# A change to a kernel

A Trainium2 kernel in raw Bass. Each change is traced through the code before it is run; then its result is given, and at the end why.

## The inputs

From the reference program:

~~~python
kernel_name = 'mk_seq_postln_d1_jaxref_r8_8e675a'
~~~

The reference program's inputs, by name, type and shape:

~~~text
L0_attn_x: float32 [4, 512, 256]
L0_attn_Wq: float32 [256, 256]
L0_attn_bq: float32 [256]
L0_attn_Wk: float32 [256, 256]
L0_attn_bk: float32 [256]
L0_attn_Wv: float32 [256, 256]
L0_attn_bv: float32 [256]
L0_attn_Wo: float32 [256, 256]
L0_attn_bo: float32 [256]
L0_ffn_w_gate: float32 [256, 8]
L0_ffn_w_gate_up: float32 [8, 256, 256]
L0_ffn_w_down: float32 [8, 128, 256]
L0_ffn_w_sh_gate_up: float32 [256, 1024]
L0_ffn_w_sh_down: float32 [512, 256]
~~~

## The kernel

This version passes the check below. Parts that the changes do not touch are left out, as marked.

~~~python
from contextlib import ExitStack
import numpy as np
import concourse.bass as bass
from concourse import mybir
F32 = mybir.dt.float32
F32R = mybir.dt.float32r
BF16 = mybir.dt.bfloat16
I32 = mybir.dt.int32
U32 = mybir.dt.uint32
ALU = mybir.AluOpType
ACT = mybir.ActivationFunctionType
AX = mybir.AxisListType
P = 128
NB, SEQ, D = 4, 512, 256
KD = D // P
NH, DH = 16, 16
HB = P // DH
NE, TOPK, IM, IS = 8, 2, 128, 512
CS = IS // P
TB = SEQ // P
T = NB * TB
TOK = NB * SEQ
NT = -(-((TOK * TOPK + NE * (P - 1)) // P) // 4) * 4
REG = TOK + P
SPARE = NE * REG
EPS_ATT, EPS_LN = 1e-6, 1e-5
AW = KD * 2 * D + KD * D + KD * D
WKV, WQ, WO = 0, KD * 2 * D, KD * 2 * D + KD * D
SH_GU = 0
SH_DN = SH_GU + KD * 2 * IS
EX = SH_DN + CS * D
EX_W = KD * 2 * IM + D
FW = EX + NE * EX_W
CHUNK = 512
NCH = FW // CHUNK
TAG = 2
HEAT = 12
DT = D + TAG
UNIT = 2
EARLY_B = 2
AHEAD = 2
RING = 4
WORDS = NT // RING + 1
WORD_TILES = RING + 2
NTW = (WORDS + 1) * RING
E_BITS = (NE - 1).bit_length()
C_ID, C_BLK = 0, P
C_HEAD = C_BLK + P
C_DEC = C_HEAD + HB
C_EPS = C_DEC + TB
C_IOTA = C_EPS + TB
C_TRI = C_IOTA + NE
C_TILE = C_TRI + P
C_TOK = C_TILE + NTW
C_FILL = C_TOK + T
NC_ = C_FILL + TAG
def build(nc, xT, x, watt, batt, bq, wffn, wgate, consts, out):
    x_scat = nc.dram_tensor("x_slots", [SPARE + P, DT], F32).ap()
    y_scat = nc.dram_tensor("y_pairs", [2 * TOK, D], F32).ap()
    ctx = ExitStack()
    with ctx:
        def sb(name, shape, dt=F32):
            return ctx.enter_context(nc.sbuf_tensor(name, shape, dt))
        def sem(name):
            return ctx.enter_context(nc.semaphore(name))
# ... lines 66 to 69 left out
        one_f = sb("one_f", [P, P], F32R)
        b_row = sb("b_row", [P, 3 * D], F32R)
        bq_sb = sb("bq_sb", [P, KD])
        wg_sb = sb("wg_sb", [P, KD, NE])
# ... lines 74 to 88 left out
        o_sb = sb("o_sb", [P, TB, DT])
        ot_hi = sb("ot_hi", [P, KD, SEQ], F32R)
        ot_lo = sb("ot_lo", [P, KD, SEQ], F32R)
        x1_t = sb("x1_t", [P, KD, SEQ])
        x1t_hi = sb("x1t_hi", [P, NB, KD, SEQ], F32R)
# ... lines 94 to 119 left out
        te_f = sb("te_f", [P, NTW])
        dst = sb("dst", [P, NT], U32)
        te_w = sb("te_w", [1, WORDS])
        te_i = sb("te_i", [1, WORDS], I32)
        b_raw = k_sb[:, 0:3, :].rearrange("p a d -> p (a d)")
        fill = sb("fill", [P, DT])
        sg, hf = xt_raw[:, 0], xt_raw[:, 1]
        hh_hi = xt_hi[:, :, :, :].rearrange("p a k n -> p (a k) n")
        hh_lo = xt_lo[:, :, :, :].rearrange("p a k n -> p (a k) n")
        def hh(b):
            if b % 2 == 0:
                return hh_hi, hh_lo
            return tuple(w[:, :].rearrange("p (c n) -> p c n", c=CS) for w in (wa_hi, wa_lo))
        xg = o_sb
        ey = x1_t[:, :, :].rearrange("p k (a n) -> p (k a) n", a=2)
        xe_hi, xe_lo = (o[:, 0, :].rearrange("p (a k n) -> p a k n", a=2, k=KD) for o in (ot_hi, ot_lo))
        he_hi, he_lo = (o[:, 1, 0:2 * IM].rearrange("p (a n) -> p a n", a=2) for o in (ot_hi, ot_lo))
        eg = q_t[:, 0, 0:2 * IM].rearrange("p (a n) -> p a n", a=2)
        eh = q_t[:, 1, 0:2 * IM].rearrange("p (a n) -> p a n", a=2)
        def homes(o):
            return o.rearrange("p (n i j d) -> p n i j d", n=1, i=UNIT, j=TOPK, d=D)
        free = [homes(k_sb[:, :, :].rearrange("p t d -> p (t d)")),
                homes(v_sb[:, :, :, :].rearrange("p t k n -> p (t k n)")[:, 0:TB * D]),
                homes(stage[:, :, :].rearrange("p a n -> p (a n)")),
                homes(x1_t[:, :, :].rearrange("p k n -> p (k n)")),
                homes(q_t[:, :, :].rearrange("p k n -> p (k n)")),
                homes(o_sb[:, :, :].rearrange("p t d -> p (t d)")[:, 0:TB * D])]
        n_pair = len(free)
        pair = [free[n % n_pair][:, 0] for n in range(T // UNIT)]
        ident = cst[:, C_ID:C_ID + P]
        blk = cst[:, C_BLK:C_BLK + P]
        headm = cst[:, C_HEAD:C_HEAD + HB]
        bank = [ctx.enter_context(nc.psum_tensor(f"bank{i}", [P, 512], F32)) for i in range(8)]
        lg_bank = bank[7][:, 0:TB * NE]
        def sum_bank(b, h):
            return bank[(4, 7)[h]] if b == NB - 1 else bank[5 + h]
        first_bank = [bank[n] for n in (0, 1, 4, 5)]
        def x1t_bank(b, m):
            return bank[(4, 6)[m]] if b == NB - 1 else bank[2 + m]
        names = """
            heat_ready b_cleared ones_ready bf_ready bias_in bias_ready cst_in small_in
            watt_in0 watt_in0b watt_in1 watt_in2 kvw_split qw_split ow_split
            xt_half_in xt_in0 xt_in1 xhi_half_out xlo_half_out xhi_ready xlo_first xlo_ready
            res_in0 res_in1 res_in2 res_in3 stage_in0 stage_in1 wf_split fill_made spare_in
            kv_mm kv_out q_mm q_out kvp_mm kvm_out num_mm o_out ot_mm ot_hi_out ot_lo_out
            y_mm r_out st_out mom_out nw_out nw_last_out x1_out
            x1t_mm x1f_out x1hi_out x1lo_out lg_mm lg_out
            hot_out gap_out exp_out wtop_out tags_out rank_mm base_out slots_out te_out rows_out pads_out pads_in
            scattered0 scattered1 scattered2 scattered3
            sgu_mm sg_out sh_out shh_out shl_out sdn_mm sres_out
            dst_out xt_e_mm xe_hi_out xe_lo_out egu_mm eg_out eh_out
            eht_mm he_hi_out he_lo_out ey_mm ey_out
            wy_out ysum_out add_out acc_out bn_out ln_out ln_last_out fin_out fin_last_out stored
            dve_chain pool_chain""".split()
        S = {n: sem(n) for n in names}
# ... lines 175 to 179 left out
        def rstd(g, link, h):
            va, y, m = nw[:, h, 0, :], nw[:, h, 1, :], nw[:, h, 3, :]
            link(g.tensor_scalar(va, mv[:, h, :, 1], EPS_LN, None, ALU.add),
                 g.tensor_scalar(m, mv[:, h, :, 0], -1.0, None, ALU.mult))
            link(g.tensor_tensor(y, va, power[:, h, :], ALU.pow))
            return g.tensor_tensor(m, m, y, ALU.mult)
        block = ctx.enter_context(nc.Block())
        @block.sync
        def _(sp):
            def load_xt(b):
                sp.dma_start(xt_raw[:, b % 2], xT[b].rearrange("p (k n) -> p k n", k=KD)).then_inc(xt_in[b % 2], 16)
            def load_res(b):
                sp.dma_start(x1[:, b * TB:(b + 1) * TB, 0:D], x[b].rearrange("(t p) d -> p t d", p=P)
                             ).then_inc(S[f"res_in{b}"], 16)
# ... lines 194 to 204 left out
            def load_chunk(i):
                if i >= 2:
                    sp.wait_ge(S["wf_split"], 2 * (i - 1))
                sp.dma_start(stage[:, i % 2, :], wffn[:, i * CHUNK:(i + 1) * CHUNK]).then_inc(stage_in[i % 2], 16)
# ... lines 209 to 228 left out
            for e in range(NE):
                pad = sp.value_load(pad_row[0:1, e:e + 1], min_val=0, max_val=SPARE - P)
                sp.dma_start(x_scat[bass.ds(pad, P), :], fill[:, :]).then_inc(S["pads_in"], 16)
            for b in range(NB):
                sp.wait_ge(S[f"scattered{b}"], 16 * TOPK * TB)
# ... lines 234 to 236 left out
            def load_tile(j, u):
                if j >= RING:
                    sp.wait_ge(S["xe_lo_out"], j - RING + 1)
                row = sp.value_load(row_i[0:1, RING - 1 + j:RING + j], min_val=0, max_val=SPARE)
                sp.dma_start(xg[:, u, :], x_scat[bass.ds(row, P), :]).then_inc(xg_in[u], 16)
            for j in range(NT):
                load_tile(j, j % RING)
            for u in range(RING):
                sp.wait_ge(ey_st[u], 16 * (NT // RING))
            for n in range(T // UNIT):
                if n >= n_pair:
# ... lines 248 to 262 left out
        def _(pe):
            mm = nc.tensor.matmul
            def split3(o, w_hi, w_lo, m_hi, m_lo, start, stop, **more):
                mm(o, w_hi, m_hi, start=start, stop=False, **more)
                mm(o, w_hi, m_lo, start=False, stop=False, **more)
                return mm(o, w_lo, m_hi, start=False, stop=stop, **more)
            def proj_kv(b, t):
# ... lines 270 to 277 left out
                for k in range(KD):
                    c = slice(t * P, (t + 1) * P)
                    w = slice(WKV + k * 2 * D, WKV + (k + 1) * 2 * D)
                    split3(o, xt_hi[:, b % 2, k, c], xt_lo[:, b % 2, k, c], wa_hi[:, w], wa_lo[:, w], k == 0, False)
                mm(o, one_f[:, :], b_row[:, 0:2 * D], start=False, stop=True).then_inc(S["kv_mm"], 1)
            def proj_q(b, ms=range(KD)):
                if b == 0:
# ... lines 285 to 296 left out
            def k_t_v(b):
                pe.wait_ge(S["kv_out"], TB * (b + 1))
                if b >= 1:
                    pe.wait_ge(S["ot_hi_out"], KD * (b - 1) + 1)
                    pe.wait_ge(S["ot_lo_out"], KD * (b - 1) + 1)
                for m in range(KD):
                    o = bank[4][:, m * (P + 1):(m + 1) * (P + 1)]
                    for t in range(TB):
                        last = mm(o, k_sb[:, t, m * P:(m + 1) * P], v_sb[:, t, m, :],
                                  start=(t == 0), stop=(t == TB - 1))
                last.then_inc(S["kvp_mm"], 1)
# ... lines 308 to 320 left out
            def o_transposed(b):
                if b >= 1:
                    pe.wait_ge(S["ot_lo_out"], KD * b)
                if b >= 2:
                    pe.wait_ge(S["lg_out"], b - 1)
                    pe.wait_ge(S["base_out"], b - 1)
                for t in range(TB):
                    pe.wait_ge(S["o_out"], TB * b + t + 1)
                    for m in range(KD):
                        last = nc.tensor.transpose(bank[(4, 7)[m]][:, t * P:(t + 1) * P],
                                                   o_sb[:, t, m * P:(m + 1) * P], ident)
                last.then_inc(S["ot_mm"], 1)
# ... lines 333 to 347 left out
            def x1_transposed(b):
                pe.wait_ge(S["x1_out"], TB * (b + 1))
                if b < NB - 2:
                    pe.wait_ge(S["q_out"], KD * (b + 3))
                for t in range(TB):
                    for m in range(KD):
                        last = nc.tensor.transpose(x1t_bank(b, m)[:, t * P:(t + 1) * P],
                                                   x1[:, b * TB + t, m * P:(m + 1) * P], ident)
                last.then_inc(S["x1t_mm"], 1)
            def router(b):
                pe.wait_ge(S["x1f_out"], KD * (b + 1))
                pe.wait_ge(S["ot_lo_out"], KD * min(b + 2, NB))
                if b >= 1:
                    pe.wait_ge(S["lg_out"], b)
                for t in range(TB):
                    for k in range(KD):
                        last = mm(lg_bank[:, t * NE:(t + 1) * NE], x1_t[:, k, t * P:(t + 1) * P], wg_sb[:, k, :],
                                  start=(k == 0), stop=(k == KD - 1))
                last.then_inc(S["lg_mm"], 1)
            def ranks(b):
                pe.wait_ge(S["hot_out"], b + 1)
                if b >= 2:
                    pe.wait_ge(S["r_out"], T)
                    pe.wait_ge(S["base_out"], b)
                o = bank[4 if b < 2 else 5][:, 0:(TB + 1) * NE]
                h = hot_m[:, b * TB * NE:(b + 1) * TB * NE]
                mm(o[:, 0:TB * NE], tri[:, :], h, start=True, stop=False, skip_group_check=True)
                for s in range(1, TB + 1):
                    last = mm(o[:, s * NE:], ones[:, :], h[:, 0:(TB + 1 - s) * NE], start=False, stop=(s == TB),
                              skip_group_check=True)
                last.then_inc(S["rank_mm"], 1)
            def shared_gu(b, c, part=None):
                i = b * CS + c
                if c == 0:
                    pe.wait_ge(S["x1hi_out"], KD * (b + 1))
                    pe.wait_ge(S["x1lo_out"], KD * (b + 1))
                if i >= 2:
                    pe.wait_ge(S["sh_out"], i - 1)
                for g in range(2) if part is None else (part,):
                    o = bank[2 * (i % 2) + g][:, :]
                    for k in range(KD):
                        w = slice(SH_GU + k * 2 * IS + g * IS + c * P, SH_GU + k * 2 * IS + g * IS + (c + 1) * P)
                        last = split3(o, wf_hi[:, w], wf_lo[:, w], x1t_hi[:, b, k, :], x1t_lo[:, b, k, :],
                                      k == 0, k == KD - 1)
                if part != 0:
                    last.then_inc(S["sgu_mm"], 1)
            def shared_dn(b, h):
                pe.wait_ge(S["shh_out"], CS * (b + 1))
                pe.wait_ge(S["shl_out"], CS * (b + 1))
                if b in (1, 2):
                    pe.wait_ge(S["sres_out"], 2 * (b - 1) + h + 1)
                m_hi, m_lo = hh(b)
                for t in (2 * h, 2 * h + 1):
# ... lines 401 to 407 left out
            def first_kv():
                def product(t, k):
                    mm(first_bank[t][:, :], xt_raw[:, 0, k, t * P:(t + 1) * P],
                       wa_raw[:, WKV + k * 2 * D:WKV + (k + 1) * 2 * D], start=(k == 0), stop=False)
                def bias(t):
                    mm(first_bank[t][:, :], one_f[:, :], b_row[:, 0:2 * D], start=False, stop=True
                       ).then_inc(S["kv_mm"], 1)
                pe.wait_ge(S["xt_half_in"], 16)
# ... lines 416 to 485 left out
            shared_gu(1, 2)
            ranks(NB - 1)
            shared_gu(1, 3)
            pe.wait_ge(S["base_out"], NB)
            shared_dn(0, 0)
            shared_dn(0, 1)
            shared_gu(2, 0)
            shared_dn(1, 0)
            shared_dn(1, 1)
            shared_gu(2, 1)
            def e_transposed(j, u, rounds):
                pe.wait_ge(xg_in[u], 16 * rounds)
                o = bank[(4, 7)[u % 2]]
                for k in range(KD):
                    last = nc.tensor.transpose(o[:, k * P:(k + 1) * P], xg[:, u, k * P:(k + 1) * P], ident)
                last.then_inc(S["xt_e_mm"], 1)
            def experts_of(q):
                word = pe.value_load(te_i[0:1, bass.ds(q, 1)], min_val=0, max_val=(1 << (E_BITS * WORD_TILES)) - 1)
                return [(word >> (E_BITS * n)) & (NE - 1) for n in range(WORD_TILES)]
            ex_hi, ex_lo = (o[:, EX:].rearrange("p (e n) -> p e n", e=NE) for o in (wf_hi, wf_lo))
            def e_gate_up(j, u, e):
                pe.wait_ge(S["xe_lo_out"], j + 1)
                o = bank[u % 2][:, 0:2 * IM]
                for k in range(KD):
                    n = slice(k * 2 * IM, (k + 1) * 2 * IM)
                    last = split3(o, xe_hi[:, u % 2, k, :], xe_lo[:, u % 2, k, :], ex_hi[:, bass.ds(e, 1), n],
                                  ex_lo[:, bass.ds(e, 1), n], k == 0, k == KD - 1)
                last.then_inc(S["egu_mm"], 1)
            def e_h_transposed(j, u):
                pe.wait_ge(S["eh_out"], j + 1)
                nc.tensor.transpose(bank[2 + u % 2][:, 0:P], eh[:, u % 2, :], ident).then_inc(S["eht_mm"], 1)
            def e_down(j, u, e):
                pe.wait_ge(S["he_lo_out"], j + 1)
                split3(bank[5 + u % 2][:, 0:D], he_hi[:, u % 2, :], he_lo[:, u % 2, :],
                       ex_hi[:, bass.ds(e, 1), KD * 2 * IM:], ex_lo[:, bass.ds(e, 1), KD * 2 * IM:],
                       True, True).then_inc(S["ey_mm"], 1)
            pe.wait_ge(S["te_out"], 1)
            pe.wait_ge(S["wf_split"], 2 * NCH)
            expert0, expert1, expert2 = experts_of(0)[RING - 1:]
            e_transposed(0, 0, 1)
            e_transposed(1, 1, 1)
            pe.wait_ge(S["sh_out"], EARLY_B * CS + AHEAD)
            e_gate_up(0, 0, expert0)
            e_transposed(2, 2, 1)
            e_gate_up(1, 1, expert1)
            e_h_transposed(0, 0)
            e_transposed(3, 3, 1)
            e_gate_up(2, 2, expert2)
            e_h_transposed(1, 1)
            pe.wait_ge(S["sres_out"], EARLY_B * 2)
            e_down(0, 0, expert0)
            for i in range(NT // RING - 1):
                experts = experts_of(i + 1)
                for v in range(RING):
                    s = i * RING + (v + 2)
                    e_transposed(s + 2, v, i + 2)
                    e_gate_up(s + 1, (v + 3) % RING, experts[v + 2])
                    e_h_transposed(s, (v + 2) % RING)
                    e_down(s - 1, (v + 1) % RING, experts[v])
            experts = experts_of(WORDS - 1)
            for s in range(NT - 2, NT + 1):
                if s + 1 < NT:
                    e_gate_up(s + 1, (s + 1) % RING, experts[s - NT + RING])
                if s < NT:
                    e_h_transposed(s, s % RING)
                e_down(s - 1, (s - 1) % RING, experts[s - NT + 2])
            pe.wait_ge(S["he_lo_out"], NT)
            for c in range(AHEAD, CS):
                shared_gu(2, c)
            for c in range(CS - 1):
                shared_gu(3, c)
            pe.wait_ge(S["ey_out"], NT)
            shared_dn(2, 0)
            shared_gu(3, CS - 1)
# ... lines 560 to 563 left out
        def _(act):
            copy, activation = nc.scalar.copy, nc.scalar.activation
            HS = SEQ // 2
            def load_half(h, into):
                act.dma_start(xt_raw[:, 0, :, h * HS:(h + 1) * HS],
                              xT[0].rearrange("p (k n) -> p k n", k=KD)[:, :, h * HS:(h + 1) * HS]).then_inc(into, 16)
# ... lines 570 to 575 left out
            def split_x_hi(b):
                act.wait_ge(xt_in[b % 2], 16 * (b // 2 + 1))
                if b >= 2:
                    act.wait_ge(S["q_mm"], KD * (b - 1))
                for k in range(KD):
                    last = copy(xt_hi[:, b % 2, k, :], xt_raw[:, b % 2, k, :])
                last.then_inc(S["xhi_ready"], 1)
            def kv_out(b, t):
                act.wait_ge(S["kv_mm"], b * TB + t + 1)
                if b >= 1 and t == 0:
                    act.wait_ge(S["kvp_mm"], b)
                o = first_bank[t] if b == 0 else bank[t % 2]
                activation(k_sb[:, t, :], o[:, 0:D], ACT.Relu, scale=cst[:, C_DEC + t:C_DEC + t + 1])
                copy(v_sb[:, t, :, 0:P], o[:, D:2 * D].rearrange("p (k n) -> p k n", k=KD)).then_inc(S["kv_out"], 1)
            def q_out(b, ms=range(KD)):
                for m in ms:
                    act.wait_ge(S["q_mm"], KD * b + m + 1)
                    if b >= 1:
                        act.wait_ge(S["num_mm"], TB * b)
                    activation(q_t[:, m, :], bank[2 + m][:, :], ACT.Relu, bias=bq_sb[:, m:m + 1]).then_inc(S["q_out"], 1)
            def ot_hi_out(b):
                act.wait_ge(S["ot_mm"], b + 1)
                if b >= 1:
                    act.wait_ge(S["y_mm"], TB * b)
                for m in range(KD):
                    copy(ot_hi[:, m, :], bank[(4, 7)[m]][:, :]).then_inc(S["ot_hi_out"], 1)
            def x1_apply(b):
                if b == NB - 1:
                    act.wait_ge(S["nw_last_out"], 1)
                else:
                    act.wait_ge(S["nw_out"], b + 1)
                for t in range(TB):
                    r = x1[:, b * TB + t, 0:D]
                    activation(r, r, ACT.Identity, scale=nw[:, b, 1, t:t + 1], bias=nw[:, b, 3, t:t + 1]
                               ).then_inc(S["x1_out"], 1)
            def x1f_out(b):
                act.wait_ge(S["x1t_mm"], b + 1)
                if b >= 1:
                    act.wait_ge(S["lg_mm"], b)
                    act.wait_ge(S["x1lo_out"], KD * b)
                for m in range(KD):
                    copy(x1_t[:, m, :], x1t_bank(b, m)[:, :]).then_inc(S["x1f_out"], 1)
                act.wait_ge(S["x1f_out"], KD * (b + 1))
                for m in range(KD):
                    copy(x1t_hi[:, b, m, :], x1_t[:, m, :]).then_inc(S["x1hi_out"], 1)
            def shared_sg(b, c):
                i = b * CS + c
                act.wait_ge(S["sgu_mm"], i + 1)
                if i >= 2:
                    act.wait_ge(S["sh_out"], i - 1)
                activation(sg[:, i % 2, :], bank[2 * (i % 2)][:, :], ACT.Silu).then_inc(S["sg_out"], 1)
            def shared_hh(b, c):
                i = b * CS + c
                act.wait_ge(S["sh_out"], i + 1)
                if c == 0 and b == 1:
                    act.wait_ge(S["y_mm"], T)
                if c == 0 and b >= 2:
                    act.wait_ge(S["sdn_mm"], 2 * (b - 1))
                copy(hh(b)[0][:, c, :], hf[:, i % 2, :]).then_inc(S["shh_out"], 1)
            for h, (loaded, done) in enumerate(((S["xt_half_in"], S["xhi_half_out"]), (xt_in[0], S["xhi_ready"]))):
                n = slice(h * SEQ // 2, (h + 1) * SEQ // 2)
                act.wait_ge(loaded, 16)
                copy(xt_hi[:, 0, :, n], xt_raw[:, 0, :, n]).then_inc(done, 1)
            act.wait_ge(S["cst_in"], 16)
            kv_out(0, 0)
# ... lines 641 to 678 left out
            shared_hh(1, 0)
            for c in range(1, CS):
                shared_sg(1, c)
                shared_hh(1, c)
            act.wait_ge(S["gap_out"], 1)
            activation(wtmp[:, 1, :], wtmp[:, 0, :], ACT.Exp).then_inc(S["exp_out"], 1)
            activation(warm[:, 1:2], warm[:, 0:1], ACT.Silu)
            for c in range(AHEAD):
                shared_sg(2, c)
                shared_hh(2, c)
            def e_x_hi(j, u):
                act.wait_ge(S["xt_e_mm"], j + 1)
                copy(xe_hi[:, u % 2, :, :], bank[(4, 7)[u % 2]][:, 0:KD * P].rearrange("p (k n) -> p k n", k=KD)
                     ).then_inc(S["xe_hi_out"], 1)
            def e_silu(j, u):
                act.wait_ge(S["egu_mm"], j + 1)
                activation(eg[:, u % 2, :], bank[u % 2][:, 0:IM], ACT.Silu).then_inc(S["eg_out"], 1)
            def e_h_hi(j, u):
                act.wait_ge(S["eht_mm"], j + 1)
                copy(he_hi[:, u % 2, :], bank[2 + u % 2][:, 0:P]).then_inc(S["he_hi_out"], 1)
            def e_y(j, u, rounds):
                act.wait_ge(S["ey_mm"], j + 1)
                if rounds is not None:
                    act.wait_ge(ey_st[u], 16 * rounds)
                copy(ey[:, u, :], bank[5 + u % 2][:, 0:D]).then_inc(S["ey_out"], 1)
            act.wait_ge(S["y_mm"], T)
            act.wait_ge(S["lg_mm"], NB)
            act.wait_ge(S["num_mm"], T)
            e_x_hi(0, 0)
            e_x_hi(1, 1)
            e_silu(0, 0)
            e_x_hi(2, 2)
            e_silu(1, 1)
            e_h_hi(0, 0)
            e_x_hi(3, 3)
            e_silu(2, 2)
            e_h_hi(1, 1)
            act.wait_ge(S["x1lo_out"], KD * NB)
            e_y(0, 0, None)
            for s in range(2, 2 + RING - 1):
                e_x_hi(s + 2, (s + 2) % RING)
                e_silu(s + 1, (s + 1) % RING)
                e_h_hi(s, s % RING)
                e_y(s - 1, s - 1, None)
            with act.Fori(0, NT // RING - 2) as i:
                for v in range(RING):
                    s = i * RING + (v + RING + 1)
                    e_x_hi(s + 2, (v + 3) % RING)
                    e_silu(s + 1, (v + 2) % RING)
                    e_h_hi(s, (v + 1) % RING)
                    e_y(s - 1, v, i + 1)
            for s in range(NT - 3, NT + 1):
                if s + 2 < NT:
                    e_x_hi(s + 2, (s + 2) % RING)
                if s + 1 < NT:
                    e_silu(s + 1, (s + 1) % RING)
                if s < NT:
                    e_h_hi(s, s % RING)
                e_y(s - 1, (s - 1) % RING, (s - 1) // RING)
            def apply_norm(b, t):
                act.wait_ge(S["ln_out"], b + 1)
                r = x1[:, b * TB + t, 0:D]
                activation(r, r, ACT.Identity, scale=nw[:, b, 1, t:t + 1], bias=nw[:, b, 3, t:t + 1]
                           ).then_inc(S["fin_out"], 1)
            def weigh(n):
                act.wait_ge(pair_in[n], 16)
                act.wait_ge(S["wtop_out"], 1)
                for i in range(n * UNIT, (n + 1) * UNIT):
                    for j in range(TOPK):
                        y = pair[n][:, i % UNIT, j, :]
                        activation(y, y, ACT.Identity, scale=w_top[:, j, i:i + 1]).then_inc(S["wy_out"], 1)
# ... lines 750 to 769 left out
        def _(dve):
            v = nc.vector
            chain = [0]
            def link(*instructions):
                for ins in instructions:
                    chain[0] += 1
                    ins.then_inc(S["dve_chain"], 1)
                dve.wait_ge(S["dve_chain"], chain[0])
            def split_w(at, n):
                raw = wa_raw[:, at:at + n]
                link(v.tensor_copy(wa_hi[:, at:at + n], raw))
                return v.tensor_tensor(wa_lo[:, at:at + n], raw, wa_hi[:, at:at + n].bitcast(F32), ALU.subtract)
            v.memset(heat[:, :], 0.0).then_inc(S["heat_ready"], 1)
            v.memset(warm[:, :], 0.0).then_inc(S["b_cleared"], 1)
# ... lines 784 to 789 left out
            def split_first_x_lo(h, made, done):
                dve.wait_ge(made, 1)
                n = slice(h * SEQ // 2, (h + 1) * SEQ // 2)
                v.tensor_tensor(xt_lo[:, 0, :, n], xt_raw[:, 0, :, n], xt_hi[:, 0, :, n].bitcast(F32), ALU.subtract
                                ).then_inc(done, 1)
            split_first_x_lo(0, S["xhi_half_out"], S["xlo_half_out"])
            dve.wait_ge(S["bias_in"], 32)
            link(v.tensor_copy(b_row[:, :], b_raw[:, :]))
            v.tensor_tensor(b_row[32:33, :], b_raw[32:33, :], b_row[32:33, :].bitcast(F32), ALU.subtract
                            ).then_inc(S["bias_ready"], 1)
            dve.wait_ge(S["watt_in1"], 16)
# ... lines 801 to 814 left out
            def kvm_out(b):
                dve.wait_ge(S["kvp_mm"], b + 1)
                if b >= 1:
                    dve.wait_ge(S["num_mm"], TB * b)
                o = bank[4][:, 0:KD * (P + 1)].rearrange("p (m n) -> p m n", m=KD)
                v.tensor_tensor(kvm[:, :, 0:P], o[:, :, 0:P], blk.unsqueeze(1).broadcast_to([P, KD, P]), ALU.mult)
                v.tensor_tensor(kvm[:, :, P:P + HB], o[:, :, P:P + 1].broadcast_to([P, KD, HB]),
                                headm.unsqueeze(1).broadcast_to([P, KD, HB]), ALU.mult).then_inc(S["kvm_out"], 1)
            def o_out(b, t):
                dve.wait_ge(S["num_mm"], TB * b + t + 1)
                o = bank[5 + t % 2][:, 0:KD * (P + HB)].rearrange("p (k n) -> p k n", k=KD)
                zt = z[:, t % 2]
                link(v.tensor_scalar(zt, o[:, :, P:P + HB], cst[:, C_EPS + t:C_EPS + t + 1], None, ALU.add))
                link(v.reciprocal(zt, zt))
                if t == 0 and b >= 1:
                    dve.wait_ge(S["ot_mm"], b)
                v.tensor_tensor(o_sb[:, t, 0:D].rearrange("p (k h e) -> p k h e", k=KD, h=HB),
                                o[:, :, 0:P].rearrange("p k (h e) -> p k h e", h=HB),
                                zt.unsqueeze(3).broadcast_to([P, KD, HB, DH]), ALU.mult).then_inc(S["o_out"], 1)
            def ot_lo_out(b):
                if b >= 1:
                    dve.wait_ge(S["y_mm"], TB * b)
                for m in range(KD):
                    dve.wait_ge(S["ot_hi_out"], KD * b + m + 1)
                    v.tensor_tensor(ot_lo[:, m, :], bank[(4, 7)[m]][:, :], ot_hi[:, m, :].bitcast(F32),
                                    ALU.subtract).then_inc(S["ot_lo_out"], 1)
            def moments(b):
                dve.wait_ge(S[f"res_in{b}"], 16)
                def stats(t):
                    dve.wait_ge(S["r_out"], TB * b + t + 1)
                    v.bn_stats(stat[:, t, :], x1[:, b * TB + t, 0:D]).then_inc(S["st_out"], 1)
# ... lines 846 to 875 left out
            def shared_h(b, c):
                i = b * CS + c
                dve.wait_ge(S["sg_out"], i + 1)
                if i >= 2:
                    dve.wait_ge(S["shh_out"], i - 1)
                    dve.wait_ge(S["shl_out"], i - 1)
                v.tensor_tensor(hf[:, i % 2, :], bank[2 * (i % 2) + 1][:, :], sg[:, i % 2, :], ALU.mult
                                ).then_inc(S["sh_out"], 1)
            def shared_lo(b, c):
                i = b * CS + c
                dve.wait_ge(S["shh_out"], i + 1)
                m_hi, m_lo = hh(b)
                v.tensor_tensor(m_lo[:, c, :], hf[:, i % 2, :], m_hi[:, c, :].bitcast(F32), ALU.subtract
                                ).then_inc(S["shl_out"], 1)
            def shared_out(b, h):
                dve.wait_ge(S["sdn_mm"], 2 * b + h + 1)
                r = x1[:, b * TB + 2 * h:b * TB + 2 * h + 2, 0:D]
                if h == 0:
                    dve.wait_ge(S[f"scattered{b}"], 16 * TOPK * TB)
                if b >= EARLY_B:
                    dve.wait_ge(S["acc_out"], (b - EARLY_B) * TB + 2 * h + 2)
                v.tensor_tensor(r, sum_bank(b, h)[:, :].rearrange("p (i d) -> p i d", i=2), r, ALU.add
                                ).then_inc(S["sres_out"], 1)
            def gap():
                v.tensor_tensor(wtmp[:, 0, :], top_v[:, :, 1], top_v[:, :, 0], ALU.subtract).then_inc(S["gap_out"], 1)
            def slots(b):
                dve.wait_ge(S["rank_mm"], b + 1)
# ... lines 903 to 914 left out
            def tile_experts():
                c, ct = cnt, cnt_i
                v.tensor_copy(pad_row[:, :], base[:, NB, :]).then_inc(S["pads_out"], 1)
                link(v.tensor_tensor(c[:, 5, :], base[:, NB, :], base[:, 0, :], ALU.subtract))
                link(v.tensor_scalar(ct[:, 0, :], c[:, 5, :], float(P - 1), None, ALU.add))
                link(v.tensor_scalar(ct[:, 1, :], ct[:, 0, :], P.bit_length() - 1, None, ALU.logical_shift_right))
# ... lines 921 to 928 left out
                link(v.tensor_reduce(row_f[:, 0, :], te_n[:, :, :], AX.X, ALU.add))
                link(v.tensor_tensor(row_f[:, 0, :], nth, row_f[:, 0, :], ALU.subtract),
                     v.tensor_scalar(row_f[:, 1, :], te_f[:, :], float(REG), None, ALU.mult))
                link(v.scalar_tensor_tensor(row_f[:, 0, :], row_f[:, 0, :], float(P), row_f[:, 1, :], ALU.mult, ALU.add),
                     v.tensor_scalar(te_f[:, :], te_f[:, :], float(NE - 1), None, ALU.min))
                v.tensor_scalar(row_i[:, :], row_f[:, 0, :], float(SPARE), None, ALU.min).then_inc(S["rows_out"], 1)
                def column(n):
                    return te_f[0:1, :].rearrange("p (q w) -> p q w", w=RING)[:, n // RING:n // RING + WORDS, n % RING]
                link(v.tensor_copy(te_w[:, :], column(WORD_TILES - 1)))
                for n in reversed(range(WORD_TILES - 1)):
# ... lines 939 to 943 left out
            def weights():
                dve.wait_ge(S["exp_out"], 1)
                link(v.tensor_scalar(wtmp[:, 2, :], wtmp[:, 1, :], 1.0, None, ALU.add))
                link(v.reciprocal(w_top[:, 0, :], wtmp[:, 2, :]))
                v.tensor_tensor(w_top[:, 1, :], wtmp[:, 1, :], w_top[:, 0, :], ALU.mult).then_inc(S["wtop_out"], 1)
                dve.wait_ge(S["wtop_out"], 1)
# ... lines 950 to 994 left out
            shared_out(0, 1)
            weights()
            shared_h(2, 0)
            shared_lo(2, 0)
            shared_out(1, 0)
            shared_out(1, 1)
            shared_h(2, 1)
            shared_lo(2, 1)
            def e_x_lo(j, u):
                dve.wait_ge(S["xe_hi_out"], j + 1)
                v.scalar_tensor_tensor(dst[:, bass.ds(j, 1)], xg[:, u, D + 1:DT], te_f[:, bass.ds(j + (RING - 1), 1)],
                                       xg[:, u, D:D + 1], ALU.not_equal, ALU.add).then_inc(S["dst_out"], 1)
                v.tensor_tensor(xe_lo[:, u % 2, :, :],
                                bank[(4, 7)[u % 2]][:, 0:KD * P].rearrange("p (k n) -> p k n", k=KD),
                                xe_hi[:, u % 2, :, :].bitcast(F32), ALU.subtract).then_inc(S["xe_lo_out"], 1)
            def e_h(j, u):
                dve.wait_ge(S["eg_out"], j + 1)
                v.tensor_tensor(eh[:, u % 2, :], bank[u % 2][:, IM:2 * IM], eg[:, u % 2, :], ALU.mult
                                ).then_inc(S["eh_out"], 1)
            def e_h_lo(j, u):
                dve.wait_ge(S["he_hi_out"], j + 1)
                v.tensor_tensor(he_lo[:, u % 2, :], bank[2 + u % 2][:, 0:P], he_hi[:, u % 2, :].bitcast(F32),
                                ALU.subtract).then_inc(S["he_lo_out"], 1)
            e_x_lo(0, 0)
            e_x_lo(1, 1)
            e_h(0, 0)
            e_x_lo(2, 2)
            e_h(1, 1)
            e_h_lo(0, 0)
            e_x_lo(3, 3)
            e_h(2, 2)
            e_h_lo(1, 1)
            with dve.Fori(0, NT // RING - 1) as i:
                for w in range(RING):
                    s = i * RING + (w + 2)
                    e_x_lo(s + 2, w)
                    e_h(s + 1, (w + 3) % RING)
                    e_h_lo(s, (w + 2) % RING)
            e_h(NT - 1, (NT - 1) % RING)
            for s in (NT - 2, NT - 1):
                e_h_lo(s, s % RING)
            def combine(n):
                dve.wait_ge(pair_in[n], 16)
                for j in reversed(range(TOPK)):
                    for i in range(n * UNIT, (n + 1) * UNIT):
                        r = x1[:, i, 0:D]
                        ins = v.scalar_tensor_tensor(r, pair[n][:, i % UNIT, j, :], w_top[:, j, i:i + 1], r,
                                                     ALU.mult, ALU.add)
                        if j == 0:
                            ins.then_inc(S["acc_out"], 1)
                    if j:
                        link(ins)
            def last_moments(b, ts):
                for t in ts:
                    if b < EARLY_B:
                        dve.wait_ge(S["add_out"], (b * TB + t) // UNIT + 1)
                    else:
                        dve.wait_ge(S["sres_out"], 2 * b + t // 2 + 1)
                    last = v.bn_stats(stat_end[:, b, t, :], x1[:, b * TB + t, 0:D])
                link(last)
                for t in ts:
                    v.bn_aggr(mv[:, b, t, :], stat_end[:, b, t, :]).then_inc(S["bn_out"], 1)
            def apply_norm(b, t):
                dve.wait_ge(S["ln_last_out"], t // 2 + 1)
                r = x1[:, b * TB + t, 0:D]
                v.tensor_scalar(r, r, mv[:, b, t, 0:1], nw[:, b, 1, t:t + 1], ALU.subtract, ALU.mult
                                ).then_inc(S["fin_last_out"], 1)
            def h_and_lo(b, c):
                shared_h(b, c)
                shared_lo(b, c)
# ... lines 1065 to 1085 left out
        def _(pool):
# ... lines 1087 to 1094 left out
            def link(*instructions):
                for ins in instructions:
                    chain[0] += 1
                    ins.then_inc(S["pool_chain"], 1)
                pool.wait_ge(S["pool_chain"], chain[0])
            def x1_norm(b):
                pool.wait_ge(S["mom_out"], TB * (b + 1))
                rstd(g, link, slice(b, b + 1)).then_inc(S["nw_last_out" if b == NB - 1 else "nw_out"], 1)
            def split_x_lo(b):
                pool.wait_ge(S["xhi_ready"], b + 1)
                for k in range(KD):
                    last = g.tensor_tensor(xt_lo[:, b % 2, k, :], xt_raw[:, b % 2, k, :],
                                           xt_hi[:, b % 2, k, :].bitcast(F32), ALU.subtract)
                last.then_inc(S["xlo_ready"], 1)
            def split_chunk(i):
                pool.wait_ge(stage_in[i % 2], 16 * (i // 2 + 1))
                c = slice(i * CHUNK, (i + 1) * CHUNK)
                g.tensor_copy(wf_hi[:, c], stage[:, i % 2, :]).then_inc(S["wf_split"], 1)
                pool.wait_ge(S["wf_split"], 2 * i + 1)
                g.tensor_tensor(wf_lo[:, c], stage[:, i % 2, :], wf_hi[:, c].bitcast(F32), ALU.subtract
                                ).then_inc(S["wf_split"], 1)
            def x1_lo(b):
                pool.wait_ge(S["x1hi_out"], KD * (b + 1))
                for m in range(KD):
                    g.tensor_tensor(x1t_lo[:, b, m, :], x1_t[:, m, :], x1t_hi[:, b, m, :].bitcast(F32),
                                    ALU.subtract).then_inc(S["x1lo_out"], 1)
            def scatter(b, part):
                if part == 0:
                    pool.wait_ge(S["slots_out"], b + 1)
                    pool.wait_ge(S["tags_out"], 2 * (b + 1))
                    pool.wait_ge(S["x1_out"], TB * (b + 1))
                half = TB // 2
                first = b * TB + part * half
                for t in range(first, first + half):
                    for j in range(TOPK):
                        pool.indirect_dma_start(out=x_scat,
                                                out_offset=bass.IndirectOffsetOnAxis(ap=slot[:, j, t:t + 1], axis=0),
                                                in_=x1[:, t, :], in_offset=None).then_inc(S[f"scattered{b}"], 16)
            def landed(b, part):
                pool.wait_ge(S[f"scattered{b}"], 16 * TOPK * (TB // 2) * (part + 1))
# ... lines 1135 to 1167 left out
            def send(j, u):
                pool.wait_ge(S["ey_out"], j + 1)
                pool.wait_ge(S["dst_out"], j + 1)
                pool.indirect_dma_start(out=y_scat, out_offset=bass.IndirectOffsetOnAxis(ap=dst[:, j:j + 1], axis=0),
                                        in_=ey[:, u, :], in_offset=None,
                                        bounds_check=2 * TOK - 1, oob_is_err=False).then_inc(ey_st[u], 16)
            for j in range(NT):
                send(j, j % RING)
            def sum_choices(n):
                pool.wait_ge(S["wy_out"], TOPK * UNIT * (n + 1))
                g.tensor_tensor(pair[n][:, :, 0, :], pair[n][:, :, 0, :], pair[n][:, :, 1, :], ALU.add
                                ).then_inc(S["ysum_out"], 1)
            def add_sum(n):
                pool.wait_ge(S["ysum_out"], n + 1)
                pool.wait_ge(S["sres_out"], n + 1)
                r = x1[:, n * UNIT:(n + 1) * UNIT, 0:D]
                g.tensor_tensor(r, pair[n][:, :, 0, :], r, ALU.add).then_inc(S["add_out"], 1)
# ... lines 1185 to 1217 left out
def rows(w):
    return w.reshape(-1, P, w.shape[-1]).transpose(1, 0, 2).reshape(P, -1)
def kernel(**inputs):
# ... lines 1221 to 1239 left out
    aps = [nc.dram_tensor(f"in_{n}", v.shape, mybir.dt.from_np(v.dtype), kind="ExternalInput").ap()
           for n, v in arrays.items()]
    out = nc.dram_tensor("out_0", [NB, SEQ, D], F32, kind="ExternalOutput").ap()
# ... lines 1243 to 1246 left out
~~~

## The check

Each version is built for the chip and then run in the instruction-level simulator with its race detector on. The run must end, and the outputs must be finite and agree with the reference within bounds. A version can fail by a data race, a semaphore race, a deadlock, NaN or inf, wrong values, a read of memory that it has not written, or a refusal by the build. The simulator fills memory that was never written with NaN and refuses most reads of bytes that still belong to an earlier tile. The race detector takes semaphore waits and drains, with what follows from them, as order. Queue order serves between TensorE's matmuls and transposes, except in the row-tile case below; on another engine it does not order a compute instruction's write after an earlier compute instruction's read, whatever the distance. It also counts as data races, when nothing orders them, two engines on one PSUM bank and 32-partition quadrant, reads included; two matmuls from different row tiles of one tiling mode into one bank and quadrant; and two Pool instructions in which different Q7 cores both read or both write the same 16 partitions, the cores being counted from each operand's start partition. A wait on an engine's compute instruction covers its earlier compute instructions. Most reads of SBUF or PSUM bytes last written under another tensor's name are refused, padding included.

## Change 1, to the kernel above

~~~diff
--- before.py
+++ after.py
@@ -132,8 +132,11 @@
             return tuple(w[:, :].rearrange("p (c n) -> p c n", c=CS) for w in (wa_hi, wa_lo))
         xg = o_sb
         ey = x1_t[:, :, :].rearrange("p k (a n) -> p (k a) n", a=2)
-        xe_hi, xe_lo = (o[:, 0, :].rearrange("p (a k n) -> p a k n", a=2, k=KD) for o in (ot_hi, ot_lo))
-        he_hi, he_lo = (o[:, 1, 0:2 * IM].rearrange("p (a n) -> p a n", a=2) for o in (ot_hi, ot_lo))
+        xe_hi, xe_lo = (o[:, :, :].rearrange("p k (a n) -> p (k a) n", a=TB // 2).rearrange(
+            "p a (k n) -> p a k n", k=KD) for o in (ot_hi, ot_lo))
+        he_hi, he_lo = (b_row[:, n * 2 * IM:(n + 1) * 2 * IM].rearrange("p (a n) -> p a n", a=2) for n in range(2))
+        def xe_bank(u):
+            return bank[(4, 7, 3, 6)[u]][:, 0:KD * P]
         eg = q_t[:, 0, 0:2 * IM].rearrange("p (a n) -> p a n", a=2)
         eh = q_t[:, 1, 0:2 * IM].rearrange("p (a n) -> p a n", a=2)
         def homes(o):
@@ -151,6 +154,7 @@
         headm = cst[:, C_HEAD:C_HEAD + HB]
         bank = [ctx.enter_context(nc.psum_tensor(f"bank{i}", [P, 512], F32)) for i in range(8)]
         lg_bank = bank[7][:, 0:TB * NE]
+        h_bank, y_bank = bank[2], bank[5]
         def sum_bank(b, h):
             return bank[(4, 7)[h]] if b == NB - 1 else bank[5 + h]
         first_bank = [bank[n] for n in (0, 1, 4, 5)]
@@ -495,7 +499,7 @@
             shared_gu(2, 1)
             def e_transposed(j, u, rounds):
                 pe.wait_ge(xg_in[u], 16 * rounds)
-                o = bank[(4, 7)[u % 2]]
+                o = xe_bank(u)
                 for k in range(KD):
                     last = nc.tensor.transpose(o[:, k * P:(k + 1) * P], xg[:, u, k * P:(k + 1) * P], ident)
                 last.then_inc(S["xt_e_mm"], 1)
@@ -508,15 +512,19 @@
                 o = bank[u % 2][:, 0:2 * IM]
                 for k in range(KD):
                     n = slice(k * 2 * IM, (k + 1) * 2 * IM)
-                    last = split3(o, xe_hi[:, u % 2, k, :], xe_lo[:, u % 2, k, :], ex_hi[:, bass.ds(e, 1), n],
+                    last = split3(o, xe_hi[:, u, k, :], xe_lo[:, u, k, :], ex_hi[:, bass.ds(e, 1), n],
                                   ex_lo[:, bass.ds(e, 1), n], k == 0, k == KD - 1)
                 last.then_inc(S["egu_mm"], 1)
             def e_h_transposed(j, u):
                 pe.wait_ge(S["eh_out"], j + 1)
-                nc.tensor.transpose(bank[2 + u % 2][:, 0:P], eh[:, u % 2, :], ident).then_inc(S["eht_mm"], 1)
+                if j >= 1:
+                    pe.wait_ge(S["he_lo_out"], j)
+                nc.tensor.transpose(h_bank[:, 0:P], eh[:, u % 2, :], ident).then_inc(S["eht_mm"], 1)
             def e_down(j, u, e):
                 pe.wait_ge(S["he_lo_out"], j + 1)
-                split3(bank[5 + u % 2][:, 0:D], he_hi[:, u % 2, :], he_lo[:, u % 2, :],
+                if j >= 1:
+                    pe.wait_ge(S["ey_out"], j)
+                split3(y_bank[:, 0:D], he_hi[:, u % 2, :], he_lo[:, u % 2, :],
                        ex_hi[:, bass.ds(e, 1), KD * 2 * IM:], ex_lo[:, bass.ds(e, 1), KD * 2 * IM:],
                        True, True).then_inc(S["ey_mm"], 1)
             pe.wait_ge(S["te_out"], 1)
@@ -525,20 +533,22 @@
             e_transposed(0, 0, 1)
             e_transposed(1, 1, 1)
             pe.wait_ge(S["sh_out"], EARLY_B * CS + AHEAD)
+            e_transposed(2, 2, 1)
             e_gate_up(0, 0, expert0)
-            e_transposed(2, 2, 1)
+            pe.wait_ge(S["sres_out"], EARLY_B * 2)
+            e_transposed(3, 3, 1)
             e_gate_up(1, 1, expert1)
             e_h_transposed(0, 0)
-            e_transposed(3, 3, 1)
+            e_transposed(4, 0, 2)
             e_gate_up(2, 2, expert2)
             e_h_transposed(1, 1)
-            pe.wait_ge(S["sres_out"], EARLY_B * 2)
             e_down(0, 0, expert0)
             for i in range(NT // RING - 1):
                 experts = experts_of(i + 1)
                 for v in range(RING):
                     s = i * RING + (v + 2)
-                    e_transposed(s + 2, v, i + 2)
+                    if s + 3 < NT:
+                        e_transposed(s + 3, (v + 1) % RING, i + 2 + (v + 1) // RING)
                     e_gate_up(s + 1, (v + 3) % RING, experts[v + 2])
                     e_h_transposed(s, (v + 2) % RING)
                     e_down(s - 1, (v + 1) % RING, experts[v])
@@ -688,48 +698,47 @@
                 shared_hh(2, c)
             def e_x_hi(j, u):
                 act.wait_ge(S["xt_e_mm"], j + 1)
-                copy(xe_hi[:, u % 2, :, :], bank[(4, 7)[u % 2]][:, 0:KD * P].rearrange("p (k n) -> p k n", k=KD)
+                copy(xe_hi[:, u, :, :], xe_bank(u).rearrange("p (k n) -> p k n", k=KD)
                      ).then_inc(S["xe_hi_out"], 1)
             def e_silu(j, u):
                 act.wait_ge(S["egu_mm"], j + 1)
                 activation(eg[:, u % 2, :], bank[u % 2][:, 0:IM], ACT.Silu).then_inc(S["eg_out"], 1)
             def e_h_hi(j, u):
                 act.wait_ge(S["eht_mm"], j + 1)
-                copy(he_hi[:, u % 2, :], bank[2 + u % 2][:, 0:P]).then_inc(S["he_hi_out"], 1)
+                copy(he_hi[:, u % 2, :], h_bank[:, 0:P]).then_inc(S["he_hi_out"], 1)
             def e_y(j, u, rounds):
                 act.wait_ge(S["ey_mm"], j + 1)
                 if rounds is not None:
                     act.wait_ge(ey_st[u], 16 * rounds)
-                copy(ey[:, u, :], bank[5 + u % 2][:, 0:D]).then_inc(S["ey_out"], 1)
+                copy(ey[:, u, :], y_bank[:, 0:D]).then_inc(S["ey_out"], 1)
             act.wait_ge(S["y_mm"], T)
             act.wait_ge(S["lg_mm"], NB)
             act.wait_ge(S["num_mm"], T)
             e_x_hi(0, 0)
             e_x_hi(1, 1)
+            e_x_hi(2, 2)
             e_silu(0, 0)
-            e_x_hi(2, 2)
+            e_x_hi(3, 3)
             e_silu(1, 1)
             e_h_hi(0, 0)
-            e_x_hi(3, 3)
+            e_x_hi(4, 0)
             e_silu(2, 2)
             e_h_hi(1, 1)
             act.wait_ge(S["x1lo_out"], KD * NB)
             e_y(0, 0, None)
             for s in range(2, 2 + RING - 1):
-                e_x_hi(s + 2, (s + 2) % RING)
+                e_x_hi(s + 3, (s + 3) % RING)
                 e_silu(s + 1, (s + 1) % RING)
                 e_h_hi(s, s % RING)
                 e_y(s - 1, s - 1, None)
             with act.Fori(0, NT // RING - 2) as i:
                 for v in range(RING):
                     s = i * RING + (v + RING + 1)
-                    e_x_hi(s + 2, (v + 3) % RING)
+                    e_x_hi(s + 3, v)
                     e_silu(s + 1, (v + 2) % RING)
                     e_h_hi(s, (v + 1) % RING)
                     e_y(s - 1, v, i + 1)
             for s in range(NT - 3, NT + 1):
-                if s + 2 < NT:
-                    e_x_hi(s + 2, (s + 2) % RING)
                 if s + 1 < NT:
                     e_silu(s + 1, (s + 1) % RING)
                 if s < NT:
@@ -1004,34 +1013,37 @@
                 dve.wait_ge(S["xe_hi_out"], j + 1)
                 v.scalar_tensor_tensor(dst[:, bass.ds(j, 1)], xg[:, u, D + 1:DT], te_f[:, bass.ds(j + (RING - 1), 1)],
                                        xg[:, u, D:D + 1], ALU.not_equal, ALU.add).then_inc(S["dst_out"], 1)
-                v.tensor_tensor(xe_lo[:, u % 2, :, :],
-                                bank[(4, 7)[u % 2]][:, 0:KD * P].rearrange("p (k n) -> p k n", k=KD),
-                                xe_hi[:, u % 2, :, :].bitcast(F32), ALU.subtract).then_inc(S["xe_lo_out"], 1)
+                v.tensor_tensor(xe_lo[:, u, :, :], xe_bank(u).rearrange("p (k n) -> p k n", k=KD),
+                                xe_hi[:, u, :, :].bitcast(F32), ALU.subtract).then_inc(S["xe_lo_out"], 1)
             def e_h(j, u):
                 dve.wait_ge(S["eg_out"], j + 1)
                 v.tensor_tensor(eh[:, u % 2, :], bank[u % 2][:, IM:2 * IM], eg[:, u % 2, :], ALU.mult
                                 ).then_inc(S["eh_out"], 1)
             def e_h_lo(j, u):
                 dve.wait_ge(S["he_hi_out"], j + 1)
-                v.tensor_tensor(he_lo[:, u % 2, :], bank[2 + u % 2][:, 0:P], he_hi[:, u % 2, :].bitcast(F32),
+                v.tensor_tensor(he_lo[:, u % 2, :], h_bank[:, 0:P], he_hi[:, u % 2, :].bitcast(F32),
                                 ALU.subtract).then_inc(S["he_lo_out"], 1)
             e_x_lo(0, 0)
             e_x_lo(1, 1)
+            e_x_lo(2, 2)
             e_h(0, 0)
-            e_x_lo(2, 2)
+            e_x_lo(3, 3)
             e_h(1, 1)
             e_h_lo(0, 0)
-            e_x_lo(3, 3)
+            e_x_lo(4, 0)
             e_h(2, 2)
             e_h_lo(1, 1)
-            with dve.Fori(0, NT // RING - 1) as i:
+            with dve.Fori(0, NT // RING - 2) as i:
                 for w in range(RING):
                     s = i * RING + (w + 2)
-                    e_x_lo(s + 2, w)
+                    e_x_lo(s + 3, (w + 1) % RING)
                     e_h(s + 1, (w + 3) % RING)
                     e_h_lo(s, (w + 2) % RING)
-            e_h(NT - 1, (NT - 1) % RING)
-            for s in (NT - 2, NT - 1):
+            for s in range(NT - RING - 2, NT):
+                if s + 3 < NT:
+                    e_x_lo(s + 3, (s + 3) % RING)
+                if s + 1 < NT:
+                    e_h(s + 1, (s + 1) % RING)
                 e_h_lo(s, s % RING)
             def combine(n):
                 dve.wait_ge(pair_in[n], 16)
~~~

### Trace

1. Hunks in order.
- H1: `xe_hi/xe_lo` become 4 slots over all of `ot_hi/ot_lo`; `he_hi/he_lo` move into `b_row`; `xe_bank(u)` is banks 4, 7, 3, 6.
- H2: `h_bank` is bank 2, `y_bank` is bank 5.
- H3: PE `e_transposed` writes `xe_bank(u)`.
- H4: PE gate-up reads slot `u`; new waits `he_lo_out >= j` and `ey_out >= j`; single h and y banks.
- H5: PE order; transposes run one tile further ahead; the `sres_out` wait moves before `e_transposed(3, 3, 1)`.
- H6: ACT uses the new banks and slots; `e_x_hi` runs one further ahead; the tail `e_x_hi` goes.
- H7: DVE likewise; `Fori` one trip shorter, longer Python tail.

2. Shapes. NT: (4096 + 1016) // 128 = 39, rounded up to 40. `[P,2,512]` with `a=2` gives `[P,4,256]`, then `[P,4,2,128]`, so slots 0 to 3 exist. `b_row` is `[P,768]` F32R; `he_hi` takes columns 0:256, `he_lo` 256:512, both in bounds. ACT and DVE write those bytes under `b_row` before `e_down` reads them, behind `he_lo_out >= j + 1`. Dtype and engines match the old operands; nothing is allocated.

3. Is `b_row` still read as bias when `e_h_hi(0,0)` overwrites it? The printed readers are the PE bias matmuls in `proj_kv` and `first_kv`; `proj_o` is left out. ACT waits `eht_mm >= 1`, a later PE instruction, which covers earlier PE work. The DVE write follows `he_hi_out`. Ordered.

4. Counts. PE transposes: tiles 0 to 4, then s = 2..36 give tiles 5..39; s = 37 is skipped. Rounds must be j // 4 + 1. i=0, v=0: tile 5, slot 1, rounds 2. v=3: tile 8, slot 0, rounds 3. i=8, v=2: tile 39, slot 3, rounds 10. All agree. ACT: tiles 0 to 4, then 5, 6, 7; `Fori` of 8 trips, s = 5..36, tiles 8..39 with slot v (tile 8 slot 0, tile 39 slot 3). DVE: `Fori` s = 2..33 gives tiles 5..36; the tail s = 34..39 gives `e_x_lo` 37..39, `e_h` 35..39, `e_h_lo` 34..39. `e_h` covers 0..2, 3..34, 35..39 and `e_h_lo` covers 0, 1, 2..33, 34..39. Each runs 40 times. The `j` in `if j >= 1` is a Python integer, since the PE loop is unrolled.

5. Deadlock? With T transpose, G gate-up, H h-transpose, Dn down, PE runs T0 T1 T2 G0 T3 G1 H0 T4 G2 H1 Dn0, then T(s+3) G(s+1) H(s) Dn(s-1). T4 needs the load behind `xe_lo_out >= 1`, met by DVE's first `e_x_lo`. H1 needs `eh_out >= 2` and `he_lo_out >= 1`; DVE reaches both after `e_x_lo(3)`, which needs T3 only, and `e_h_lo(0)` needs H0. Dn0 needs `he_lo_out >= 1`. In the loop, T(s+3) needs `xe_lo_out >= s`, long passed. H(s) needs `e_h(s)` and `e_h_lo(s-1)` from DVE trip s-1, which rest on T(s+2), G(s), H(s-1). Dn(s-1) needs `ey_out >= s - 1`, that is `e_y(s-2)` in ACT trip s-1, resting on Dn(s-2) and the send of tile s-6. The moved `sres_out >= 4` is met before DVE's first `e_x_lo`. Every wait points backwards.

6. Reuse of xe banks and slots. T(j) overwrites the bank of tile j-4. It waits on `xg_in`, whose load waited `xe_lo_out >= j - 3`; that is `e_x_lo(j-4)`, itself behind `xe_hi_out`. Both readers are done. ACT's write of `xe_hi` slot u follows `xt_e_mm >= j + 1`, and G(j-4) precedes T(j) on PE (G0 before T4, G1 before T5). ACT and DVE reads of one bank are serialised by `xe_hi_out`.

7. First uses. Bank 3 at T2: the last reader is `shared_h(2,1)`, i = 9, `bank[2*1+1]`, which is `sh_out` count 10; the wait `EARLY_B * CS + AHEAD` = 10 stands just before T2. Bank 6 at T3: `shared_out(1,1)` reads `bank[6]`, count 4, and `sres_out >= 4` now precedes T3. Bank 5 at Dn0 is covered by the same wait. Bank 2 at H0: `shared_sg(2,1)` is behind `sh_out` 10 through `sg_out`. The upper half of `ot_hi/ot_lo` is covered by `y_mm >= T` on ACT, with DVE following.

8. Single banks. H(j) waits `he_lo_out >= j`, so both reads of tile j-1 in bank 2 are finished. Dn(j) waits `ey_out >= j` for ACT's read of bank 5. `he` slot j%2: ACT writes after H(j), and Dn(j-2) precedes H(j) on PE (Dn0 before H2). Closed by `eht_mm`.

9. Banks 0 and 1 have no explicit wait: G(j) overwrites `bank[j % 2]`, read by `e_silu(j-2)` and `e_h(j-2)`. Previously `xe_lo_out >= j + 1` implied this; now `e_x_lo(j)` comes earlier, so the cover must be found again. G2: PE passed H0, which waited `eh_out >= 1`, so `e_h(0)` and, through `eg_out`, `e_silu(0)` are done. G3 follows H1 (`eh_out >= 2`). G(s+1) follows H(s-1) of the previous trip (`eh_out >= s`, tile s-1). G39 follows H37. Covered throughout.

10. `eg` slot: `e_silu(j)` follows G(j), which follows the wait on `e_h(j-2)`. `eh` slot: `e_h(j)` follows `eg_out`, hence G(j), and H(j-2) precedes G(j) on PE. `xg` slot: the load of tile j waits on `e_x_lo(j-4)`, which follows T(j-4) through ACT and comes after the `dst` read on DVE. All three hold.

11. After the expert loop. `he_lo_out >= 40` precedes `shared_gu(2,2)` (banks 0, 1) and `shared_gu(2,3)` (banks 2, 3). `e_h_lo(39)` is the last DVE expert instruction, after `e_x_lo(38)` on bank 3 and `e_x_lo(39)` on bank 6, so the wait covers those, plus the ACT reads behind them. `shared_dn(2,0)` writes bank 5 behind `ey_out >= 40`. The tail of `shared_dn` and the later PE calls are left out. No printed instruction reads the bias in `b_row` afterwards.

12. Semaphores. Each counter keeps one incrementing engine; `xg_in[u]` keeps one load in flight per slot, since the next load waits on the consumer. The new waits use existing monotone counts.

13. No fault was found in the printed lines. The riskiest access is G(j) writing banks 0 and 1 after its old cover was shifted; `pe.wait_ge(S["eh_out"], j + 1)` in the preceding `e_h_transposed` closes it. Next is T2 into bank 3, closed by the `sh_out` wait. The version is expected to pass.

Verdict before the run: it passes the check (chance of passing: 88 in 100).

### Result

The version passed the check. It also gave the right result on a Trainium2 chip.

## Why change 1 passed

A near version failed with a data race:

~~~text
PsumBankConflict: PSUM bank conflict (core 0): Activation READ(bank4) and the earlier PE WRITE(bank4) both use PSUM bank 4, partitions 0-31, and nothing orders them: the earlier instruction is PE instruction #670 and engine Activation is only synchronized with PE instructions through #666.
Prior Instruction I-1719 :  PE Matmult out=[dt.float32@bank4_set+384:[[512, 128], [1, 128]]] in=[dt.float32@cst_set:[[474, 128], [1, 128]], dt.float32@o_sb_set+644:[[1032, 128], [1, 128]]] start_tensor_calc=True stop_tensor_calc=True is_transpose=True tile_size=(128, 128) tile_position=(0, 0)  update:S[xt_e_mm]++1
[cut]
~~~

From that version to this one:

~~~diff
--- before.py
+++ after.py
@@ -137,5 +137,5 @@
         he_hi, he_lo = (b_row[:, n * 2 * IM:(n + 1) * 2 * IM].rearrange("p (a n) -> p a n", a=2) for n in range(2))
         def xe_bank(u):
-            return bank[(4, 7)[u % 2]][:, (u // 2) * KD * P:(u // 2 + 1) * KD * P]
+            return bank[(4, 7, 3, 6)[u]][:, 0:KD * P]
         eg = q_t[:, 0, 0:2 * IM].rearrange("p (a n) -> p a n", a=2)
         eh = q_t[:, 1, 0:2 * IM].rearrange("p (a n) -> p a n", a=2)
@@ -155,4 +155,5 @@
         bank = [ctx.enter_context(nc.psum_tensor(f"bank{i}", [P, 512], F32)) for i in range(8)]
         lg_bank = bank[7][:, 0:TB * NE]
+        h_bank, y_bank = bank[2], bank[5]
         def sum_bank(b, h):
             return bank[(4, 7)[h]] if b == NB - 1 else bank[5 + h]
@@ -517,8 +518,12 @@
             def e_h_transposed(j, u):
                 pe.wait_ge(S["eh_out"], j + 1)
-                nc.tensor.transpose(bank[2 + u % 2][:, 0:P], eh[:, u % 2, :], ident).then_inc(S["eht_mm"], 1)
+                if j >= 1:
+                    pe.wait_ge(S["he_lo_out"], j)
+                nc.tensor.transpose(h_bank[:, 0:P], eh[:, u % 2, :], ident).then_inc(S["eht_mm"], 1)
             def e_down(j, u, e):
                 pe.wait_ge(S["he_lo_out"], j + 1)
-                split3(bank[5 + u % 2][:, 0:D], he_hi[:, u % 2, :], he_lo[:, u % 2, :],
+                if j >= 1:
+                    pe.wait_ge(S["ey_out"], j)
+                split3(y_bank[:, 0:D], he_hi[:, u % 2, :], he_lo[:, u % 2, :],
                        ex_hi[:, bass.ds(e, 1), KD * 2 * IM:], ex_lo[:, bass.ds(e, 1), KD * 2 * IM:],
                        True, True).then_inc(S["ey_mm"], 1)
@@ -528,7 +533,8 @@
             e_transposed(0, 0, 1)
             e_transposed(1, 1, 1)
+            pe.wait_ge(S["sh_out"], EARLY_B * CS + AHEAD)
             e_transposed(2, 2, 1)
-            pe.wait_ge(S["sh_out"], EARLY_B * CS + AHEAD)
             e_gate_up(0, 0, expert0)
+            pe.wait_ge(S["sres_out"], EARLY_B * 2)
             e_transposed(3, 3, 1)
             e_gate_up(1, 1, expert1)
@@ -537,5 +543,4 @@
             e_gate_up(2, 2, expert2)
             e_h_transposed(1, 1)
-            pe.wait_ge(S["sres_out"], EARLY_B * 2)
             e_down(0, 0, expert0)
             for i in range(NT // RING - 1):
@@ -701,10 +706,10 @@
             def e_h_hi(j, u):
                 act.wait_ge(S["eht_mm"], j + 1)
-                copy(he_hi[:, u % 2, :], bank[2 + u % 2][:, 0:P]).then_inc(S["he_hi_out"], 1)
+                copy(he_hi[:, u % 2, :], h_bank[:, 0:P]).then_inc(S["he_hi_out"], 1)
             def e_y(j, u, rounds):
                 act.wait_ge(S["ey_mm"], j + 1)
                 if rounds is not None:
                     act.wait_ge(ey_st[u], 16 * rounds)
-                copy(ey[:, u, :], bank[5 + u % 2][:, 0:D]).then_inc(S["ey_out"], 1)
+                copy(ey[:, u, :], y_bank[:, 0:D]).then_inc(S["ey_out"], 1)
             act.wait_ge(S["y_mm"], T)
             act.wait_ge(S["lg_mm"], NB)
@@ -1017,5 +1022,5 @@
             def e_h_lo(j, u):
                 dve.wait_ge(S["he_hi_out"], j + 1)
-                v.tensor_tensor(he_lo[:, u % 2, :], bank[2 + u % 2][:, 0:P], he_hi[:, u % 2, :].bitcast(F32),
+                v.tensor_tensor(he_lo[:, u % 2, :], h_bank[:, 0:P], he_hi[:, u % 2, :].bitcast(F32),
                                 ALU.subtract).then_inc(S["he_lo_out"], 1)
             e_x_lo(0, 0)
~~~

The change holds because each of the four in-flight tiles gets a PSUM bank of its own: `bank[(4, 7, 3, 6)[u]]`. TensorE now transposes three tiles ahead, so neighbouring tiles are written while earlier ones are still read by `e_x_hi` and `e_x_lo`. With one bank per slot, the only reuse is tile j over tile j-4, ordered by `sp.wait_ge(S["xe_lo_out"], j - RING + 1)` through `xg_in[u]`.

The near version used `bank[(4, 7)[u % 2]][:, (u // 2) * KD * P:...]`, so slots 0 and 2 shared bank 4 in columns 0:256 and 256:512. The message shows a PE transpose writing `bank4_set+384` from `o_sb_set+644`; 644 = 2·258 + 128, so slot 2, k = 1. The unordered Activation read is likely `e_x_hi` of slot 0, which waits only on `xt_e_mm >= j + 1`. The rule comes from the Trainium skill, "PSUM — Partial Sum Buffer": two engines on one bank and quadrant collide even at disjoint columns, with wrong data. The message agrees.

Banks 3 and 6 were freed by the single `h_bank` and `y_bank`, guarded by `he_lo_out >= j` and `ey_out >= j`. Their first uses are guarded by the `sh_out` and `sres_out` waits moved ahead of `e_transposed(2, 2, 1)` and `e_transposed(3, 3, 1)`. Omitting those waits: not run.

The trace in hindsight. Steps 6 and 7 decided it: one bank per slot with reuse ordered through `xe_lo_out`, and first uses of banks 3 and 6 behind `sh_out >= 10` and `sres_out >= 4`.

Step 5's "Dn0 needs `he_lo_out >= 1`" is true, though H1 has already waited for that count. Step 5's "`e_x_lo(3)`, which needs T3 only" holds in the ACT order given. Step 3's list of printed readers of `b_row` leaves out DVE's own read of `b_row[32:33, :]` in the bias split, which signals `bias_ready`; the pass bears its conclusion out. 

Step 13 ranked G(j) on banks 0 and 1 as riskiest; the near run points to bank sharing among `xe_bank` slots, which the trace never posed as a question. Steps 3 and 11 rested on left-out lines (what step 3 calls `proj_o`, the tail of `shared_dn` and the later PE calls); the pass settles both.

To carry over. When a TensorE pipeline is deepened and more tiles sit in PSUM at once, check that each tile being written has a bank no other engine is still reading, since disjoint columns do not separate them. Check also that each newly borrowed bank has a wait on its last reader before the first write.
